# A change to a kernel

A Trainium2 kernel in Tile for eight cores. Each change is traced through the code before it is run; then its result is given, and at the end why.

## The kernel

This version passes the check below.

~~~python
import concourse.bass as bass
import concourse.tile as tile
from concourse import mybir
from concourse.masks import make_identity, make_upper_triangular
from concourse.kernels.custom_comms.mesh import tile_mesh_allgather_device
F32 = mybir.dt.float32
I32 = mybir.dt.int32
BF = mybir.dt.bfloat16
ACT = mybir.ActivationFunctionType
OP = mybir.AluOpType
D = 512
DI = 1024
NH = 16
HD = 64
DP = 2192
L = 1024
BLOCKS = [2, 2, 2, 2]
NB = len(BLOCKS)
NCH = max(BLOCKS)
BT = NCH * 128
EPS = 1e-5
LN2 = 0.6931471805599453
GROUPS = [list(range(8))]
def input_shard_spec():
    b = ("core_a", "core_b", "hbm")
    return {"L0_attn_x": (b, None, None), "L0_c": (b, None)}
def kernel(tc, ins, outs):
    nc = tc.nc
    out = outs[0]
    x_in = ins["L0_attn_x"]
    v, s, g, t = nc.vector, nc.scalar, nc.gpsimd, nc.tensor
    with (
        tc.sbuf_pool(name="const", bufs=1) as const,
        tc.sbuf_pool(name="work", bufs=2) as work,
        tc.sbuf_pool(name="small", bufs=2) as small,
        tc.psum_pool(name="psB", bufs=8) as psB,
        tc.tile_pool(name="dram", bufs=3, space=bass.MemoryType.DRAM) as dram,
    ):
        def B(shape=(128, 512), dt=F32):
            return psB.tile(list(shape), dt, name="B")
        def G2(shape, dt=BF):
            return work.tile(list(shape), dt, name="g2", bufs=8)
        def F2(shape, dt=BF):
            return work.tile(list(shape), dt, name="f2", bufs=6)
        def TH():
            return work.tile([128, 512], BF, name="th", bufs=4)
        cr4 = TH()[0:4, 0:128]
        nc.sync.dma_start(out=cr4, in_=ins["L0_c"][:, :].rearrange("o (k p) -> (o k) p", p=128))
        wm_view = ins["L0_wmod"][:, :].rearrange("(k p) n -> p k n", p=128)
        def load_wmod(i):
            w = work.tile([128, 4, 512], BF, name="raw", bufs=3)
            nc.sync.dma_start(out=w[:], in_=wm_view[:, :, i * 512:(i + 1) * 512])
            return w
        def load_x(c, name="xt"):
            xt = work.tile([128, D], BF, name=name, bufs=2 if name == "xt" else 1)
            nc.sync.dma_start(out=xt[:], in_=x_in[0, c * 128:(c + 1) * 128, :])
            return xt
        wm_pre = {1: load_wmod(1), 0: load_wmod(0)}
        x_pre = {c: load_x(c) for c in range(2)}
        vrow = TH()[0:40, 0:128]
        rows = ((0, ins["L0_attn_ln_w"][:, :].rearrange("l (k p) -> (l k) p", p=128)),
                (8, ins["L0_attn_ln_b"][:, :].rearrange("l (k p) -> (l k) p", p=128)),
                (16, ins["L0_attn_rms_w"][:, :].rearrange("l (k p) -> (l k) p", p=128)),
                (32, ins["L0_ffn_mu_r"][:].rearrange("(k p) -> k p", p=128)),
                (36, ins["L0_ffn_mu_k"][:].rearrange("(k p) -> k p", p=128)))
        for r0, ap in rows:
            nc.gpsimd.dma_start(out=vrow[r0:r0 + ap.shape[0]], in_=ap)
        rb = const.tile([128, 3, 2, NH], BF, name="rb")
        for i, n in enumerate(("dt_bias", "A_log", "D")):
            nc.gpsimd.dma_start(out=rb[:, i], in_=ins[f"L0_attn_{n}"][:, :].unsqueeze(0).to_broadcast([128, 2, NH]))
        wrow = TH()[0:18]
        nc.gpsimd.dma_start(out=wrow, in_=ins["L0_attn_conv_w"][:, :, :].rearrange("l (f p) q -> (l f) (p q)", p=128))
        crow = const.tile([128, 1152], BF, name="crow")
        v.memset(crow[:], 0.0)
        for l in range(2):
            nc.gpsimd.dma_start(out=crow[32 * l:32 * l + 1], in_=ins["L0_attn_conv_b"][l].unsqueeze(0))
        winT, woT = [], []
        for l in range(2):
            winT.append(const.tile([128, 4, DP], BF, name=f"winT{l}"))
            woT.append(const.tile([128, 8, D], BF, name=f"woT{l}"))
        wf = {n: const.tile([128, 4, D], BF, name=f"w{n}T") for n in "rkv"}
        nc.sync.dma_start_transpose(out=winT[0][:], in_=ins["L0_attn_in_proj_w"][0])
        nc.sync.dma_start_transpose(out=woT[0][:], in_=ins["L0_attn_out_proj_w"][0])
        def late_weights():
            nc.sync.dma_start_transpose(out=winT[1][:], in_=ins["L0_attn_in_proj_w"][1])
            nc.sync.dma_start_transpose(out=woT[1][:], in_=ins["L0_attn_out_proj_w"][1])
            for n in "krv":
                nc.sync.dma_start_transpose(out=wf[n][:], in_=ins[f"L0_ffn_W_{n}"][:, :])
        ident = const.tile([128, 128], BF, name="ident")
        make_identity(nc, ident[:])
        mhalf = const.tile([128, 1], F32, name="mhalf")
        v.memset(mhalf[:], -0.5)
        pc0 = B((128, 4), BF)
        t.transpose(pc0[:], cr4, ident[0:4, 0:4])
        cf = small.tile([128, 4], F32, name="cf")
        th0 = small.tile([128, 4], F32, name="cth")
        s.activation(th0[:], pc0[:], ACT.Tanh, scale=0.5)
        v.tensor_scalar(out=cf[:], in0=pc0[:], scalar1=0.5, scalar2=None, op0=OP.mult)
        csf = const.tile([128, 4], F32, name="csf")
        v.scalar_tensor_tensor(out=csf[:], in0=th0[:], scalar=1.0, in1=cf[:], op0=OP.add, op1=OP.mult)
        cs = const.tile([128, 3, 4], BF, name="cs")
        for i in range(3):
            v.tensor_copy(out=cs[:, i], in_=csf[:])
            if i < 2:
                v.tensor_tensor(out=csf[:], in0=csf[:], in1=cs[:, i], op=OP.subtract)
        def make_csb():
            res = []
            for i in range(3):
                pb = TH()
                v.tensor_copy(out=pb[:].rearrange("p (k m) -> p k m", k=4), in_=cs[:, i].unsqueeze(2).to_broadcast([128, 4, 128]))
                res.append(pb)
            return res
        csb = make_csb()
        def mod_row(i, csb):
            w = wm_pre.pop(i, None) or load_wmod(i)
            ps = B()
            for q in range(3):
                for k in range(4):
                    t.matmul(ps[:], csb[q][:, 128 * k:128 * k + 128], w[:, k, :], start=q + k == 0, stop=q + k == 5)
            return ps
        ca1 = const.tile([128, D], BF, name="ca1")
        v.tensor_scalar(out=ca1[:], in0=mod_row(1, csb)[:], scalar1=1.0, scalar2=None, op0=OP.add)
        sa = const.tile([128, D], BF, name="sa")
        v.tensor_copy(out=sa[:], in_=mod_row(0, csb)[:])
        pv0 = B((128, 40), BF)
        t.transpose(pv0[:], vrow, ident[0:40, 0:40])
        vcol = const.tile([128, 40], F32, name="vcol")
        v.tensor_copy(out=vcol[:], in_=pv0[:])
        lnw = [vcol[:, 0:4], vcol[:, 4:8]]
        lnb = [vcol[:, 8:12], vcol[:, 12:16]]
        rmsw = [vcol[:, 16:24], vcol[:, 24:32]]
        mur, muk = vcol[:, 32:36], vcol[:, 36:40]
        dtb, negA, diag, DI_ = [], [], [], []
        for l in range(2):
            dtb.append(rb[:, 0, l])
            na = const.tile([128, NH], F32, name=f"negA{l}")
            s.activation(na[:], rb[:, 1, l], ACT.Exp)
            v.tensor_scalar(out=na[:], in0=na[:], scalar1=-1.0, scalar2=None, op0=OP.mult)
            negA.append(na)
        U = const.tile([128, 128], F32, name="U")
        make_upper_triangular(nc, U[:], 1.0, True)
        ones = const.tile([128, 128], F32, name="ones")
        g.memset(ones[:], 1.0)
        Lt, Rt, C0t, C1t, Btt, Pt, Ft = [], [], [], [], [], [], []
        for i in range(3):
            lt = const.tile([99, NCH, 2, 128], BF, name=f"Lt{i}")
            if i == 0:
                g.memset(lt[:], 0.0)
                for q in range(2):
                    sl = lt[0:96, :, q, 64 * q:64 * q + 64]
                    g.affine_select(out=sl, in_=sl, compare_op=OP.is_ge, fill=-1e9, base=-32,
                                    pattern=[[0, NCH], [-1, 64]], channel_multiplier=1)
                g.memset(lt[0:32], 0.0)
                g.memset(lt[96:99], 1.0)
                for q, fill in enumerate((0.0, -1e9)):
                    sl = lt[96:99, :, :, 64 * q:64 * q + 64].rearrange("p c q s -> p (c q) s")
                    g.affine_select(out=sl, in_=sl, compare_op=OP.is_ge, fill=fill, base=1,
                                    pattern=[[0, 2 * NCH], [0, 64]], channel_multiplier=-1)
            else:
                g.tensor_copy(out=lt[:], in_=Lt[0][:])
            Lt.append(lt)
            c0 = const.tile([128, BT], BF, name=f"C0{i}")
            c1 = const.tile([128, BT], BF, name=f"C1{i}")
            g.memset(c0[64:128], 0.0)
            g.memset(c1[0:64], 0.0)
            C0t.append(c0)
            C1t.append(c1)
            Ft.append(const.tile([96, NCH, 128], BF, name=f"Ft{i}"))
        for i in range(2):
            rt = const.tile([99, NH, 128], BF, name=f"Rt{i}")
            if i == 0:
                g.memset(rt[:], 0.0)
                r2 = rt[0:96].rearrange("p h (q t) -> p (h q) t", q=2)
                g.affine_select(out=r2, in_=r2, compare_op=OP.not_equal, fill=1.0, base=-32,
                                pattern=[[0, 2 * NH], [-1, 64]], channel_multiplier=1)
                for p0 in (0, -16):
                    g.affine_select(out=rt[0:32], in_=rt[0:32], compare_op=OP.not_equal, fill=-1.0, base=p0,
                                    pattern=[[-1, NH], [0, 128]], channel_multiplier=1)
                g.memset(rt[96:99, :, 0:64], 1.0)
            else:
                g.tensor_copy(out=rt[:], in_=Rt[0][:])
            Rt.append(rt)
            bt = const.tile([128, 192], BF, name=f"Bt{i}")
            g.memset(bt[:], 0.0)
            Btt.append(bt)
            pt = const.tile([128, NCH, 4, 32], BF, name=f"Pt{i}")
            g.memset(pt[:], 0.0)
            Pt.append(pt)
        hot = []
        for l in range(2):
            o = const.tile([128, BT], BF, name=f"hot{l}")
            g.memset(o[:], 0.0)
            g.memset(o[32 * l:32 * l + 1], 1.0)
            hot.append(o)
        pw0 = B((128, 4, 18), BF)
        wr = wrow.rearrange("r (p q) -> r q p", q=4)
        for q in range(4):
            t.transpose(pw0[:, q, :], wr[:, q, :], ident[0:18, 0:18])
        cw = const.tile([128, 18, 4], BF, name="cw")
        v.tensor_scalar(out=cw[:], in0=pw0[:].rearrange("p q f -> p f q"), scalar1=0.5, scalar2=None, op0=OP.mult)
        def layer_consts(l, eng):
            cr = crow[32 * l:32 * l + 1]
            v.tensor_scalar(out=cr, in0=cr, scalar1=0.5, scalar2=None, op0=OP.mult)
            dg = const.tile([128, 36, 128], BF, name=f"diag{l}")
            wq = cw[:, 9 * l:9 * l + 9].rearrange("p f q -> p (f q)")
            for a in (32, 0, 8, 16, 24):
                b = min(a + 8, 36)
                eng.tensor_tensor(out=dg[:, a:b], in0=ident[:].unsqueeze(1).to_broadcast([128, b - a, 128]),
                                  in1=wq[:, a:b].unsqueeze(2).to_broadcast([128, b - a, 128]), op=OP.mult)
            diag.append(dg)
            di = const.tile([128, NH, 128], BF, name=f"DI{l}")
            for a in (0, 8):
                eng.tensor_tensor(out=di[:, a:a + 8], in0=ident[:].unsqueeze(1).to_broadcast([128, 8, 128]),
                                  in1=rb[:, 2, l, a:a + 8].unsqueeze(2).to_broadcast([128, 8, 128]), op=OP.mult)
            DI_.append(di)
        late = {}
        def late_mod():
            csb2 = make_csb()
            def gate(i, mul):
                ps = mod_row(i, csb2)
                sg = F2([128, D], F32)
                v.tensor_scalar(out=sg[:], in0=ps[:], scalar1=0.0, scalar2=2.0 * mul, op0=OP.is_ge, op1=OP.mult)
                v.tensor_scalar(out=sg[:], in0=sg[:], scalar1=-mul, scalar2=None, op0=OP.add)
                ab = F2([128, D], F32)
                s.activation(ab[:], ps[:], ACT.Abs)
                v.tensor_scalar(out=ab[:], in0=ab[:], scalar1=0.25, scalar2=None, op0=OP.max)
                o = const.tile([128, D], BF, name=f"gate{i}")
                v.tensor_tensor(out=o[:], in0=sg[:], in1=ab[:], op=OP.mult)
                return o
            late["ga"] = gate(2, 1.0)
            late["gb"] = gate(5, 0.5)
            ps = B()
            for j in range(8):
                if j % 4 == 0:
                    w = load_wmod(3 + j // 4)
                for k in range(4):
                    c0 = j % 4 * 128
                    t.matmul(ps[:, j:j + 1], w[:, k, c0:c0 + 128], cs[:, 0, k:k + 1], start=k == 0, stop=k == 3)
            sbc = const.tile([128, 8], F32, name="sbc")
            v.tensor_copy(out=sbc[:], in_=ps[:, 0:8])
            v.tensor_scalar(out=sbc[:, 4:8], in0=sbc[:, 4:8], scalar1=1.0, scalar2=None, op0=OP.add)
            late["sbc"] = sbc
        def fold_rms(l, eng):
            for k in range(8):
                eng.tensor_scalar(out=woT[l][:, k, :], in0=woT[l][:, k, :], scalar1=rmsw[l][:, k:k + 1], scalar2=None,
                                op0=OP.mult)
        def stats(src):
            st = small.tile([128, 6], F32, name="st", bufs=4)
            v.bn_stats(out=st[:], in_=src)
            mv = small.tile([128, 2], F32, name="mv", bufs=4)
            v.bn_aggr(out=mv[:], in_=st[:])
            rs = small.tile([128, 1], F32, name="rs", bufs=4)
            v.tensor_scalar(out=rs[:], in0=mv[:, 1:2], scalar1=EPS, scalar2=None, op0=OP.add)
            g.tensor_tensor(out=rs[:], in0=rs[:], in1=mhalf[:], op=OP.pow)
            return mv, rs
        def layernorm(src, dst):
            mv, rs = stats(src)
            v.tensor_scalar(out=dst, in0=src, scalar1=mv[:, 0:1], scalar2=rs[:], op0=OP.subtract, op1=OP.mult)
        hres = {}
        state = [[None, None], [None, None]]
        rawprev = [None, None]
        seq = [0]
        cseq = [0]
        def make_h0(c):
            hres[c] = work.tile([128, D], BF, name="h", bufs=6)
            xt = x_pre.pop(c, None) or load_x(c)
            mv, rs = stats(xt[:])
            h0 = F2([128, D], F32)
            v.scalar_tensor_tensor(out=h0[:], in0=xt[:], scalar=mv[:, 0:1], in1=ca1[:], op0=OP.subtract, op1=OP.mult)
            v.scalar_tensor_tensor(out=hres[c][:], in0=h0[:], scalar=rs[:], in1=sa[:], op0=OP.mult, op1=OP.add)
        def transposed(srcs, wcol, bcol, dst, off):
            n = len(srcs) * 128
            ps = B((128, 4, n), BF)
            for j, src in enumerate(srcs):
                for k in range(4):
                    t.transpose(ps[:, k, j * 128:(j + 1) * 128], src[:, k * 128:(k + 1) * 128], ident[:])
            for k in range(4):
                s.activation(dst[:, k, off:off + n], ps[:, k, :], ACT.Identity, scale=wcol[:, k:k + 1],
                             bias=bcol[:, k:k + 1])
        def mamba_head(l, b):
            W = winT[l]
            c_first = sum(BLOCKS[:b])
            nch = BLOCKS[b]
            bt_ = nch * 128
            bi = seq[0] % 3
            pi_ = seq[0] % 2
            seq[0] += 1
            hn = []
            for j in range(nch):
                c = c_first + j
                if l == 0:
                    make_h0(c)
                n = work.tile([128, D], BF, name="hn", bufs=2)
                layernorm(hres[c][:], n[:])
                hn.append(n)
            hT = work.tile([128, 4, bt_], BF, name="hT", bufs=3)
            transposed(hn, lnw[l], lnb[l], hT, 0)
            pdt = B((128, nch, NH))
            for j in range(nch):
                for k in range(4):
                    t.matmul(pdt[:, j, :], hT[:, k, j * 128:(j + 1) * 128], W[:, k, 2176:2192], start=k == 0, stop=k == 3)
            def sm(name):
                return small.tile([128, nch * NH], F32, name=name)
            def r3(ap):
                return ap.rearrange("p (c h) -> p c h", c=nch)
            X = sm("X")
            v.tensor_tensor(out=r3(X[:]), in0=pdt[:], in1=dtb[l].unsqueeze(1).to_broadcast([128, nch, NH]), op=OP.add)
            u = sm("u")
            v.scalar_tensor_tensor(out=u[:], in0=X[:], scalar=-1.0, in1=X[:], op0=OP.mult, op1=OP.min)
            s.activation(u[:], u[:], ACT.Exp)
            y0 = sm("y0")
            v.tensor_scalar(out=y0[:], in0=u[:], scalar1=-0.30685282, scalar2=1.0, op0=OP.mult, op1=OP.add)
            v.tensor_tensor(out=y0[:], in0=y0[:], in1=u[:], op=OP.mult)
            E0 = sm("E0")
            s.activation(E0[:], y0[:], ACT.Exp)
            den, num = sm("den"), sm("num")
            v.scalar_tensor_tensor(out=den[:], in0=u[:], scalar=1.0, in1=E0[:], op0=OP.add, op1=OP.add)
            v.scalar_tensor_tensor(out=num[:], in0=u[:], scalar=1.0, in1=E0[:], op0=OP.add, op1=OP.subtract)
            v.reciprocal(out=den[:], in_=den[:])
            v.tensor_tensor(out=num[:], in0=num[:], in1=den[:], op=OP.mult)
            v.scalar_tensor_tensor(out=y0[:], in0=num[:], scalar=2.0, in1=y0[:], op0=OP.mult, op1=OP.add)
            dt = sm("dt")
            v.scalar_tensor_tensor(out=dt[:], in0=X[:], scalar=0.0, in1=y0[:], op0=OP.max, op1=OP.add)
            a = sm("a")
            v.tensor_tensor(out=r3(a[:]), in0=r3(dt[:]), in1=negA[l][:].unsqueeze(1).to_broadcast([128, nch, NH]), op=OP.mult)
            ld = sm("ld")
            v.tensor_scalar(out=ld[:], in0=dt[:].bitcast(I32), scalar1=LN2 / 2 ** 23, scalar2=-(127 - 0.043) * LN2,
                            op0=OP.mult, op1=OP.add)
            E1 = sm("E0")
            s.activation(E1[:], ld[:], ACT.Exp)
            den, num = sm("den"), sm("num")
            v.tensor_tensor(out=den[:], in0=dt[:], in1=E1[:], op=OP.add)
            v.tensor_tensor(out=num[:], in0=dt[:], in1=E1[:], op=OP.subtract)
            v.reciprocal(out=den[:], in_=den[:])
            v.tensor_tensor(out=num[:], in0=num[:], in1=den[:], op=OP.mult)
            v.scalar_tensor_tensor(out=ld[:], in0=num[:], scalar=2.0, in1=ld[:], op0=OP.mult, op1=OP.add)
            pc = B((128, 2, nch, NH))
            t.matmul(pc[:, 0], U[:], r3(a[:]), start=True, stop=True)
            t.matmul(pc[:, 1], ones[:], r3(a[:]), start=True, stop=True)
            e = small.tile([128, nch, NH], F32, name="e", bufs=3)
            s.activation(e[:], pc[:, 0], ACT.Exp)
            dend = small.tile([128, nch, 8], F32, name="dend", bufs=3)
            s.activation(dend[0:64], pc[0:64, 1, :, 0:8], ACT.Exp)
            s.activation(dend[64:128], pc[64:128, 1, :, 8:16], ACT.Exp)
            cc = sm("cc")
            v.tensor_tensor(out=r3(cc[:]), in0=pc[:, 0], in1=r3(ld[:]), op=OP.subtract)
            P_ = Pt[pi_][:, 0:nch]
            v.tensor_copy(out=P_[:, :, 0, 0:NH], in_=r3(cc[:]))
            v.tensor_tensor(out=P_[:, :, 0, NH:32], in0=r3(cc[:]), in1=P_[:, :, 0, 0:NH], op=OP.subtract)
            v.tensor_copy(out=P_[:, :, 2, 0:NH], in_=pc[:, 0])
            v.tensor_tensor(out=P_[:, :, 2, NH:32], in0=pc[:, 0], in1=P_[:, :, 2, 0:NH], op=OP.subtract)
            wv = small.tile([128, nch, NH], F32, name="wv", bufs=3)
            v.tensor_tensor(out=wv[:], in0=pc[:, 1], in1=r3(cc[:]), op=OP.subtract)
            s.activation(wv[:], wv[:], ACT.Exp)
            pT = B((128, nch, 128), BF)
            for j in range(nch):
                t.transpose(pT[:, j, :], P_[:, j].rearrange("p q h -> p (q h)"), ident[:])
            Lc, Fc = Lt[bi], Ft[bi]
            v.tensor_copy(out=Lc[0:32, 0:nch], in_=pT[0:32].unsqueeze(2).to_broadcast([32, nch, 2, 128]))
            v.tensor_copy(out=Fc[64:96, 0:nch], in_=pT[64:96])
            return dict(W=W, hT=hT, bi=bi, e=e, dend=dend, wv=wv, c_first=c_first, nch=nch, bt_=bt_)
        def mamba_mid(l, ctx):
            W, hT, bi, nch, bt_ = ctx["W"], ctx["hT"], ctx["bi"], ctx["nch"], ctx["bt_"]
            raw = work.tile([128, 9, 3 + BT], BF, name="raw", bufs=3)
            if rawprev[l] is None:
                g.memset(raw[:, :, 0:3], 0.0)
            else:
                rp, o = rawprev[l]
                g.tensor_copy(out=raw[:, :, 0:3], in_=rp[:, :, o:o + 3])
            rawprev[l] = (raw, bt_)
            for f0 in (8, 0, 2, 4, 6):
                nf = 1 if f0 == 8 else 2
                ps = B((128, nf, bt_))
                for f in range(nf):
                    for k in range(4):
                        o = DI + (f0 + f) * 128
                        t.matmul(ps[:, f, :], W[:, k, o:o + 128], hT[:, k, :], start=k == 0, stop=k == 3)
                s.copy(out=raw[:, f0:f0 + nf, 3:3 + bt_], in_=ps[:])
            pb = B((128, bt_))
            t.matmul(pb[:], crow[:, 1024:1152], hot[l][:, 0:bt_], start=True, stop=False)
            for k in range(4):
                t.matmul(pb[:], diag[l][:, 32 + k, :], raw[:, 8, k:k + bt_], start=False, stop=k == 3)
            tb = work.tile([128, bt_], BF, name="tb", bufs=1)
            s.activation(tb[:], pb[:], ACT.Tanh)
            BC = work.tile([128, bt_], BF, name="BC", bufs=3)
            v.scalar_tensor_tensor(out=BC[:], in0=tb[:], scalar=1.0, in1=pb[:], op0=OP.add, op1=OP.mult)
            C0, C1 = C0t[bi], C1t[bi]
            nc.sync.dma_start(out=C0[0:64, 0:bt_], in_=BC[64:128])
            g.tensor_copy(out=C1[64:128, 0:bt_], in_=BC[64:128])
            ctx.update(raw=raw, BC=BC, C0=C0, C1=C1)
        def mamba_chunk(l, ctx, j):
                W, hT, e, dend, wv, raw, BC, C0, C1 = (ctx[n] for n in ("W", "hT", "e", "dend", "wv", "raw", "BC", "C0", "C1"))
                Lc, Fc = Lt[ctx["bi"]], Ft[ctx["bi"]]
                c = ctx["c_first"] + j
                ci = cseq[0] % 2
                cseq[0] += 1
                sl = slice(j * 128, (j + 1) * 128)
                Rc = Rt[ci]
                nc.sync.dma_start(out=Rc[96:98].rearrange("o h t -> o (h t)"), in_=Fc[64:96, j, :])
                xs = work.tile([128, NH, HD], BF, name="xs", bufs=3)
                xs2 = xs[:].rearrange("p h d -> p (h d)")
                for n in range(2):
                    px = B()
                    t.matmul(px[:], hot[l][:, 0:128], crow[:, n * 512:(n + 1) * 512], start=True, stop=False)
                    for f in range(4):
                        for k in range(4):
                            t.matmul(px[:, f * 128:(f + 1) * 128], raw[:, 4 * n + f, j * 128 + k:j * 128 + k + 128],
                                     diag[l][:, (4 * n + f) * 4 + k, :], start=False, stop=(k == 3 and f == 3))
                    tx = TH()
                    s.activation(tx[:], px[:], ACT.Tanh)
                    v.scalar_tensor_tensor(out=xs2[:, n * 512:(n + 1) * 512], in0=tx[:], scalar=1.0, in1=px[:], op0=OP.add, op1=OP.mult)
                pg = B((128, 128))
                t.matmul(pg[:], BC[:, sl], C0[:, sl], start=True, stop=True)
                G = work.tile([128, 128], BF, name="G")
                s.copy(out=G[:], in_=pg[:])
                M = []
                for n in range(2):
                    m = G2([128, 8, 128])
                    for q in range(2):
                        pe = B((128, 8, 64))
                        t.matmul(pe[:], Lc[:, j, q, :], Rc[:, 8 * n:8 * n + 8, 64 * q:64 * q + 64], start=True, stop=True)
                        s.activation(m[:, :, 64 * q:64 * q + 64], pe[:], ACT.Exp)
                    v.tensor_tensor(out=m[:], in0=m[:], in1=G[:].unsqueeze(1).to_broadcast([128, 8, 128]), op=OP.mult)
                    M.append(m)
                Sf, Sb = state[l]
                t1 = None
                if c > 0:
                    t1 = G2([128, NH, HD])
                    for n, Cn in enumerate((C0, C1)):
                        pi = B((128, 8, HD))
                        t.matmul(pi[:].rearrange("p h d -> p (h d)"), Cn[:, sl], Sb[:], start=True, stop=True)
                        v.tensor_tensor(out=t1[:, 8 * n:8 * n + 8], in0=pi[:],
                                        in1=e[:, j, 8 * n:8 * n + 8].unsqueeze(2).to_broadcast([128, 8, HD]), op=OP.mult)
                if c < 7:
                    xw = G2([128, NH, HD])
                    g.tensor_tensor(out=xw[:], in0=xs[:], in1=wv[:, j, :].unsqueeze(2).to_broadcast([128, NH, HD]), op=OP.mult)
                    pbt = B((128, 128), BF)
                    t.transpose(pbt[:], BC[:, sl], ident[:])
                    Bt = Btt[ci]
                    v.tensor_copy(out=Bt[:, 64:128], in_=pbt[:, 0:HD])
                    pst = B()
                    t.matmul(pst[:], Bt[:, 64:192], xw[:, 0:8, :].rearrange("p h d -> p (h d)"), start=True, stop=False)
                    t.matmul(pst[:], Bt[:, 0:128], xw[:, 8:16, :].rearrange("p h d -> p (h d)"), start=False, stop=True)
                    if c == 0:
                        Sf = const.tile([128, 512], F32, name=f"S{l}")
                        v.tensor_copy(out=Sf[:], in_=pst[:])
                    else:
                        g.tensor_tensor(out=Sf[:].rearrange("p (h d) -> p h d", h=8), in0=Sf[:].rearrange("p (h d) -> p h d", h=8),
                                        in1=dend[:, j, :].unsqueeze(2).to_broadcast([128, 8, HD]), op=OP.mult)
                        v.tensor_tensor(out=Sf[:], in0=Sf[:], in1=pst[:], op=OP.add)
                    Sb = work.tile([128, 512], BF, name="Sb", bufs=3)
                    s.copy(out=Sb[:], in_=Sf[:])
                    state[l] = [Sf, Sb]
                sz = work.tile([128, DI], BF, name="sz", bufs=2)
                for n in range(2):
                    pz = B()
                    for k in range(4):
                        t.matmul(pz[:], hT[:, k, sl], W[:, k, n * 512:(n + 1) * 512], start=k == 0, stop=k == 3)
                    tz = TH()
                    s.activation(tz[:], pz[:], ACT.Tanh, scale=0.5)
                    v.scalar_tensor_tensor(out=sz[:, n * 512:(n + 1) * 512], in0=tz[:], scalar=1.0, in1=pz[:], op0=OP.add, op1=OP.mult)
                for n in range(2):
                    py = B()
                    for h in range(8):
                        t.matmul(py[:, h * HD:(h + 1) * HD], DI_[l][:, 8 * n + h, :], xs[:, 8 * n + h, :], start=h == 0, stop=False)
                    if t1 is not None:
                        t.matmul(py[:], ident[:], t1[:, 8 * n:8 * n + 8, :].rearrange("p h d -> p (h d)"), start=False, stop=False)
                    for h in range(8):
                        t.matmul(py[:, h * HD:(h + 1) * HD], M[n][:, h, :], xs[:, 8 * n + h, :], start=False, stop=h == 7)
                    hs = slice(n * 512, (n + 1) * 512)
                    v.tensor_tensor(out=sz[:, hs], in0=py[:], in1=sz[:, hs], op=OP.mult)
                sq = G2([128, DI])
                ss = small.tile([128, 1], F32, name="ss", bufs=3)
                s.activation(sq[:], sz[:], ACT.Square, accum_out=ss[:])
                g.tensor_scalar(out=ss[:], in0=ss[:], scalar1=1.0 / DI, scalar2=4 * EPS, op0=OP.mult, op1=OP.add)
                g.tensor_tensor(out=ss[:], in0=ss[:], in1=mhalf[:], op=OP.pow)
                pyt = B((128, 8, 128), BF)
                for k in range(8):
                    t.transpose(pyt[:, k, :], sz[:, k * 128:(k + 1) * 128], ident[:])
                yT = G2([128, 8, 128])
                v.tensor_copy(out=yT[:], in_=pyt[:])
                po = B()
                for k in range(8):
                    t.matmul(po[:], yT[:, k, :], woT[l][:, k, :], start=k == 0, stop=k == 7)
                v.scalar_tensor_tensor(out=hres[c][:], in0=po[:], scalar=ss[:], in1=hres[c][:], op0=OP.mult, op1=OP.add)
        fprev = [None]
        def ffn(b):
            nch = BLOCKS[b]
            bt_ = nch * 128
            c_first = sum(BLOCKS[:b])
            hn, x1 = [], []
            for j in range(nch):
                c = c_first + j
                h = F2([128, D], F32)
                x1.append(h)
                g.tensor_tensor(out=h[:], in0=hres[c][:], in1=late["ga"][:], op=OP.mult)
                g.tensor_tensor(out=h[:], in0=h[:], in1=load_x(c, "xf")[:], op=OP.add)
                n = work.tile([128, D], BF, name="hn", bufs=2)
                layernorm(h[:], n[:])
                hn.append(n)
            fT = work.tile([128, 4, 2 + bt_], BF, name="fT")
            if fprev[0] is None:
                g.memset(fT[:, :, 0:2], 0.0)
            else:
                fp, o = fprev[0]
                g.tensor_copy(out=fT[:, :, 0:2], in_=fp[:, :, o:o + 2])
            fprev[0] = (fT, bt_)
            sbc = late["sbc"]
            transposed(hn, sbc[:, 4:8], sbc[:, 0:4], fT, 2)
            dl = F2([128, 4, bt_])
            g.tensor_tensor(out=dl[:], in0=fT[:, :, 2:2 + bt_], in1=fT[:, :, 1:1 + bt_], op=OP.subtract)
            mix = []
            for mu in (muk, mur):
                m = F2([128, 4, bt_])
                for k in range(4):
                    v.scalar_tensor_tensor(out=m[:, k, :], in0=dl[:, k, :], scalar=mu[:, k:k + 1], in1=fT[:, k, 1:1 + bt_],
                                           op0=OP.mult, op1=OP.add)
                mix.append(m)
            xk, xr = mix
            ka = F2([128, 4, bt_])
            for m2 in range(2):
                pk = B((128, 2, bt_))
                for mm in range(2):
                    for k in range(4):
                        o = (m2 * 2 + mm) * 128
                        t.matmul(pk[:, mm, :], wf["k"][:, k, o:o + 128], xk[:, k, :], start=k == 0, stop=k == 3)
                s.activation(ka[:, m2 * 2:m2 * 2 + 2, :], pk[:], ACT.Relu)
            g.tensor_tensor(out=ka[:], in0=ka[:], in1=ka[:], op=OP.mult)
            for j in range(nch):
                c = c_first + j
                sl = slice(j * 128, (j + 1) * 128)
                pr = B()
                for k in range(4):
                    t.matmul(pr[:], xr[:, k, sl], wf["r"][:, k, :], start=k == 0, stop=k == 3)
                tr = TH()
                s.activation(tr[:], pr[:], ACT.Tanh, scale=0.5)
                pv = B()
                for k in range(4):
                    t.matmul(pv[:], ka[:, k, sl], wf["v"][:, k, :], start=k == 0, stop=k == 3)
                rv = F2([128, D], F32)
                v.scalar_tensor_tensor(out=rv[:], in0=tr[:], scalar=1.0, in1=pv[:], op0=OP.add, op1=OP.mult)
                g.tensor_tensor(out=rv[:], in0=rv[:], in1=late["gb"][:], op=OP.mult)
                o = work.tile([128, D], BF, name="o")
                g.tensor_tensor(out=o[:], in0=rv[:], in1=x1[j][:], op=OP.add)
                allo = dram.tile([8, 128, D], BF, name="allo")
                tile_mesh_allgather_device(tc, allo[:], o[:], "R P F -> S R P F", replica_groups=GROUPS)
                nc.sync.dma_start(out=out[:, c * 128:(c + 1) * 128, :], in_=allo[:])
        H = {(0, 0): mamba_head(0, 0)}
        layer_consts(0, v)
        mamba_mid(0, H[0, 0])
        late_weights()
        for st in range(NB + 2):
            if 0 <= st - 2 < NB:
                ffn(st - 2)
            if 0 <= st - 1 < NB:
                H[1, st - 1] = mamba_head(1, st - 1)
            if st + 1 < NB:
                H[0, st + 1] = mamba_head(0, st + 1)
            if st == 0:
                fold_rms(0, v)
                layer_consts(1, g)
                fold_rms(1, g)
                late_mod()
            if 0 <= st - 1 < NB:
                mamba_mid(1, H[1, st - 1])
            for j in range(NCH):
                if 0 <= st - 1 < NB and j < BLOCKS[st - 1]:
                    mamba_chunk(1, H[1, st - 1], j)
                if st < NB and j < BLOCKS[st]:
                    mamba_chunk(0, H[0, st], j)
            if st + 1 < NB:
                mamba_mid(0, H[0, st + 1])
~~~

## The check

Each version is built for the chip and then run in the instruction-level simulator with its race detector on. The run must end, and the outputs must be finite and agree with the reference within bounds. A version can fail by a data race, a semaphore race, a deadlock, NaN or inf, wrong values, a read of memory that it has not written, or a refusal by the build. The simulator fills memory that was never written with NaN and refuses most reads of bytes that still belong to an earlier tile. Tile gives a tile its slot at its first write; tiles of one tag take their slots in the order in which the code first writes them, while other ready work may be reordered; a deadlock over slots is found when the kernel is built.

## Change 1, to the kernel above

~~~diff
--- before.py
+++ after.py
@@ -39,9 +39,9 @@
         def B(shape=(128, 512), dt=F32):
             return psB.tile(list(shape), dt, name="B")
         def G2(shape, dt=BF):
-            return work.tile(list(shape), dt, name="g2", bufs=8)
+            return work.tile(list(shape), dt, name="g2", bufs=9)
         def F2(shape, dt=BF):
-            return work.tile(list(shape), dt, name="f2", bufs=6)
+            return work.tile(list(shape), dt, name="f2", bufs=7)
         def TH():
             return work.tile([128, 512], BF, name="th", bufs=4)
         cr4 = TH()[0:4, 0:128]
@@ -52,7 +52,7 @@
             nc.sync.dma_start(out=w[:], in_=wm_view[:, :, i * 512:(i + 1) * 512])
             return w
         def load_x(c, name="xt"):
-            xt = work.tile([128, D], BF, name=name, bufs=2 if name == "xt" else 1)
+            xt = work.tile([128, D], BF, name=name, bufs=2)
             nc.sync.dma_start(out=xt[:], in_=x_in[0, c * 128:(c + 1) * 128, :])
             return xt
         wm_pre = {1: load_wmod(1), 0: load_wmod(0)}
@@ -64,12 +64,12 @@
                 (32, ins["L0_ffn_mu_r"][:].rearrange("(k p) -> k p", p=128)),
                 (36, ins["L0_ffn_mu_k"][:].rearrange("(k p) -> k p", p=128)))
         for r0, ap in rows:
-            nc.gpsimd.dma_start(out=vrow[r0:r0 + ap.shape[0]], in_=ap)
+            nc.sync.dma_start(out=vrow[r0:r0 + ap.shape[0]], in_=ap)
         rb = const.tile([128, 3, 2, NH], BF, name="rb")
         for i, n in enumerate(("dt_bias", "A_log", "D")):
-            nc.gpsimd.dma_start(out=rb[:, i], in_=ins[f"L0_attn_{n}"][:, :].unsqueeze(0).to_broadcast([128, 2, NH]))
+            nc.scalar.dma_start(out=rb[:, i], in_=ins[f"L0_attn_{n}"][:, :].unsqueeze(0).to_broadcast([128, 2, NH]))
         wrow = TH()[0:18]
-        nc.gpsimd.dma_start(out=wrow, in_=ins["L0_attn_conv_w"][:, :, :].rearrange("l (f p) q -> (l f) (p q)", p=128))
+        nc.scalar.dma_start(out=wrow, in_=ins["L0_attn_conv_w"][:, :, :].rearrange("l (f p) q -> (l f) (p q)", p=128))
         crow = const.tile([128, 1152], BF, name="crow")
         v.memset(crow[:], 0.0)
         for l in range(2):
@@ -79,7 +79,8 @@
             winT.append(const.tile([128, 4, DP], BF, name=f"winT{l}"))
             woT.append(const.tile([128, 8, D], BF, name=f"woT{l}"))
         wf = {n: const.tile([128, 4, D], BF, name=f"w{n}T") for n in "rkv"}
-        nc.sync.dma_start_transpose(out=winT[0][:], in_=ins["L0_attn_in_proj_w"][0])
+        for a, b in ((2176, 2192), (1024, 1600), (1600, 2176), (0, 1024)):
+            nc.sync.dma_start_transpose(out=winT[0][:, :, a:b], in_=ins["L0_attn_in_proj_w"][0, a:b, :])
         nc.sync.dma_start_transpose(out=woT[0][:], in_=ins["L0_attn_out_proj_w"][0])
         def late_weights():
             nc.sync.dma_start_transpose(out=winT[1][:], in_=ins["L0_attn_in_proj_w"][1])
@@ -130,7 +131,7 @@
         lnb = [vcol[:, 8:12], vcol[:, 12:16]]
         rmsw = [vcol[:, 16:24], vcol[:, 24:32]]
         mur, muk = vcol[:, 32:36], vcol[:, 36:40]
-        dtb, negA, diag, DI_ = [], [], [], []
+        dtb, negA, diag = [], [], []
         for l in range(2):
             dtb.append(rb[:, 0, l])
             na = const.tile([128, NH], F32, name=f"negA{l}")
@@ -208,11 +209,6 @@
                 eng.tensor_tensor(out=dg[:, a:b], in0=ident[:].unsqueeze(1).to_broadcast([128, b - a, 128]),
                                   in1=wq[:, a:b].unsqueeze(2).to_broadcast([128, b - a, 128]), op=OP.mult)
             diag.append(dg)
-            di = const.tile([128, NH, 128], BF, name=f"DI{l}")
-            for a in (0, 8):
-                eng.tensor_tensor(out=di[:, a:a + 8], in0=ident[:].unsqueeze(1).to_broadcast([128, 8, 128]),
-                                  in1=rb[:, 2, l, a:a + 8].unsqueeze(2).to_broadcast([128, 8, 128]), op=OP.mult)
-            DI_.append(di)
         late = {}
         def late_mod():
             csb2 = make_csb()
@@ -262,7 +258,7 @@
         seq = [0]
         cseq = [0]
         def make_h0(c):
-            hres[c] = work.tile([128, D], BF, name="h", bufs=6)
+            hres[c] = work.tile([128, D], BF, name="h", bufs=8)
             xt = x_pre.pop(c, None) or load_x(c)
             mv, rs = stats(xt[:])
             h0 = F2([128, D], F32)
@@ -451,6 +447,8 @@
                     Sb = work.tile([128, 512], BF, name="Sb", bufs=3)
                     s.copy(out=Sb[:], in_=Sf[:])
                     state[l] = [Sf, Sb]
+                xd = G2([128, NH, HD])
+                g.tensor_tensor(out=xd[:], in0=xs[:], in1=rb[:, 2, l].unsqueeze(2).to_broadcast([128, NH, HD]), op=OP.mult)
                 sz = work.tile([128, DI], BF, name="sz", bufs=2)
                 for n in range(2):
                     pz = B()
@@ -461,8 +459,7 @@
                     v.scalar_tensor_tensor(out=sz[:, n * 512:(n + 1) * 512], in0=tz[:], scalar=1.0, in1=pz[:], op0=OP.add, op1=OP.mult)
                 for n in range(2):
                     py = B()
-                    for h in range(8):
-                        t.matmul(py[:, h * HD:(h + 1) * HD], DI_[l][:, 8 * n + h, :], xs[:, 8 * n + h, :], start=h == 0, stop=False)
+                    t.matmul(py[:], ident[:], xd[:, 8 * n:8 * n + 8, :].rearrange("p h d -> p (h d)"), start=True, stop=False)
                     if t1 is not None:
                         t.matmul(py[:], ident[:], t1[:, 8 * n:8 * n + 8, :].rearrange("p h d -> p (h d)"), start=False, stop=False)
                     for h in range(8):
@@ -548,25 +545,25 @@
         H = {(0, 0): mamba_head(0, 0)}
         layer_consts(0, v)
         mamba_mid(0, H[0, 0])
-        late_weights()
+        fold_rms(0, v)
         for st in range(NB + 2):
-            if 0 <= st - 2 < NB:
-                ffn(st - 2)
             if 0 <= st - 1 < NB:
                 H[1, st - 1] = mamba_head(1, st - 1)
             if st + 1 < NB:
                 H[0, st + 1] = mamba_head(0, st + 1)
+            if 0 <= st - 1 < NB:
+                mamba_mid(1, H[1, st - 1])
+            for j in range(NCH):
+                if st < NB and j < BLOCKS[st]:
+                    mamba_chunk(0, H[0, st], j)
+                if 0 <= st - 1 < NB and j < BLOCKS[st - 1]:
+                    mamba_chunk(1, H[1, st - 1], j)
+            if st + 1 < NB:
+                mamba_mid(0, H[0, st + 1])
+            if 0 <= st - 2 < NB:
+                ffn(st - 2)
             if st == 0:
-                fold_rms(0, v)
+                late_weights()
                 layer_consts(1, g)
                 fold_rms(1, g)
                 late_mod()
-            if 0 <= st - 1 < NB:
-                mamba_mid(1, H[1, st - 1])
-            for j in range(NCH):
-                if 0 <= st - 1 < NB and j < BLOCKS[st - 1]:
-                    mamba_chunk(1, H[1, st - 1], j)
-                if st < NB and j < BLOCKS[st]:
-                    mamba_chunk(0, H[0, st], j)
-            if st + 1 < NB:
-                mamba_mid(0, H[0, st + 1])
~~~

### Trace

1. The diff in order.
   - Tag `g2` goes 8→9, `f2` 6→7, `xf` 1→2, and `h` 6→8.
   - The five `vrow` DMAs move to `nc.sync`. The three `rb` DMAs and the `wrow` DMA move to `nc.scalar`.
   - The `winT[0]` transpose is cut into four column ranges.
   - `DI_` and its tiles go.
   - A new `xd` (tag `g2`) is made on GpSimd from `xs` and `rb[:, 2, l]`. One identity matmul per half replaces eight diagonal ones.
   - The schedule: `fold_rms(0, v)` moves before the loop. `late_weights`, `layer_consts(1, g)`, `fold_rms(1, g)` and `late_mod` move to the end of st 0. `ffn` moves to the end of a trip. Layer 0's chunk now precedes layer 1's.

2. Space. `g2` is 8·128·2 = 2048 B, so +2048. `f2` is 2048 B, so +2048. `xf` adds 1024 and `h` adds 2·1024 = 2048. The sum is 7168 B per partition. The removed `DI0` and `DI1` were 16·128·2 = 4096 B each, 8192 B in all. The net is −1024 B, so the kernel shrinks.

3. Moved DMAs: does any of them cast? The Trainium skill's DMA page makes a casting DMA GpSimd-only. The printed lines do not give the dtypes of `ln_w`, `dt_bias` or `conv_w`. The inputs loaded to BF tiles by `nc.sync` in the passing version (`L0_c`, `L0_wmod`, `L0_attn_x`) and the transposed weights are 2-byte, which points to uniform bf16. A float32 parameter among the moved ones would be refused, and that residue stays open. The shapes are legal: the source broadcast in `rb` repeats the source only, and `vrow` rows 0–39 are still all written (8+8+16+4+4).

4. Transpose pieces. The ranges 2176–2192, 1024–1600, 1600–2176 and 0–1024 have lengths 16, 576, 576, 1024, which sum to 2192 with no gap. All are multiples of 16. The start bytes are 4352, 2048, 3200 and 0, all multiples of 32. The source `[0, a:b, :]` is [n, 512] and the target is [128, 4, n] with middle step `DP`, the same step as in the whole tile. The pieces stay on one queue (SP), so no second transposing stream arises.

5. `xd`. Who writes `rb[:, 2, l]`? The third loop DMA (`D`) fills [128, 2, NH] before any chunk. `xs` is written by the two `scalar_tensor_tensor` halves. All operands are in SBUF, so GpSimd may read them; the broadcast has the shape that `xw` uses. The neighbour on GpSimd is `xw` or the `Sf` scaling, neither of which writes `xs`. Semaphores follow from tile accesses.

6. Accumulation in `py`. The first matmul now has `start=True` over all 512 columns, clearing the bank's bits and setting every column. `t1` adds with `start=False`, then eight `M` matmuls add per 64 columns, with `stop` at h == 7. For c = 0, `t1` is None and the group goes from `xd` straight to `M`. The PSUM page's rule is met: only the first matmul clears. The value `ident·xd` equals D·x rounded to bf16, one extra rounding of about 2^-9 on one term, comparable to that of the other bf16 products.

7. Slots of `g2`. One chunk writes m0, m1, t1, xw, xd, sq, yT: seven at most. Could chunk n+1's m0 hold a slot that chunk n needs? First writes follow code order, so chunk n's yT is placed before it, and every release hangs on work of the same chunk. Nine slots suffice.

8. Slots of `f2` in `ffn`. x1 (2), dl, xk, xr, ka are six, and rv is a seventh; dl is free after the mixes. `make_h0` and `gate` hold one or two each. No cycle.

9. Slots of `raw` (3), the tightest.
   - The order is w1, w0, raw00; at st 0 raw01 takes a freed weight slot and copies from raw00. Then come w2, w5, w3, w4 in `late_mod`, with raw01 live and raw00 done: two slots serve four short tiles.
   - A strict round robin would put w3 on raw01's slot, and raw01 lives until raw02, which comes later. The same rule would have put w3 on raw00's slot in the unchanged order, also held by a later raw01, and that version builds. Slots come from a free pool, so this closes.
   - st 1: raw10 with raw01, then raw02 copies from raw01: three live. st 2: raw11 copies from raw10 while raw02 is live: three. raw03 copies from raw02 with raw11: three. It fits.

10. Slots of `th` and the others. `late_mod` holds three `csb` tiles after the chunks of st 0, and those chunks' `tx` and `tz` end on their own reads. `hT` has three: at st 2 those of (0,2), (1,1), (0,3), with (1,0) finished in st 1. `BC` has the same three or fewer. `Sb` has layer 0 old, layer 0 new and layer 1: three. `h` has eight slots for eight chunks, so no reuse at all.

11. Order of values.
    - `fold_rms(0, v)` follows `woT[0]`'s transpose and `vcol`, and precedes chunk (0,0).
    - `winT[1]`, `woT[1]`, `diag[1]` and crow row 32 are written at the end of st 0, and `mamba_head(1, 0)` reads at st 1.
    - `crow` row 32 is read unscaled by layer 0's matmuls but against `hot[0]` zeros; the rewrite is a tracked access.
    - `late` is filled in st 0; `ffn(0)` reads at st 2.
    - Head (1, st−1) reads `hres` after chunk (0, st−1) of the previous trip. `ffn(st−2)` at st reads after chunk (1, st−2) at st−1. The last is st 5, `ffn(3)`, after chunk (1,3) at st 4.

12. Shared constants `Lt`, `C0t`, `Rt`. Head order gives bi 0, 1, 2, 0, 1, 2, 0, 1. At st 1 head (0,2) takes 0, whose user (0,0) finished in st 0. At st 2, (1,1) takes 1 after (0,1) and (0,3) takes 2 after (1,0). `Rt` alternates by `cseq`, now with layer 0 first; each DMA into rows 96–97 waits on the previous reader as a tile access.

13. Weighing. Nothing traced fails on any schedule. The riskiest new access is the GpSimd read of `rb[:, 2, l]` for `xd`, closed by the `D` DMA into `rb[:, i]` ahead of every chunk. The open remainders are unprinted dtypes on the HWDGE DMAs and the strided transpose target, either of which would be a build refusal. The forecast is a pass.

Verdict before the run: it passes the check (chance of passing: 86 in 100).

### Result

The version passed the check.

## Why change 1 passed

A near version deadlocked:

~~~text
concourse.bass_interp.DeadlockException: Deadlock detected!
Tile xf_3089 (needed by I-3090, InstDMACopy from kernel.py::56) is waiting for a slot of tag 'xf' (without tag= or offset=, a tile's tag is its name) of pool 'work' (bufs=1); all of that tag's slots are held by xf_3075.
Tile h_2176 (needed by I-2188, InstTensorScalarPtr from kernel.py::271) is waiting for a slot of tag 'h' (without tag= or offset=, a tile's tag is its name) of pool 'work' (bufs=6); all of that tag's slots are held by h_1193, h_1215, h_288, h_308, h_483, h_505.
If the tiles on a line above must be live at the same time, raise bufs= for their tag or give some of them another tag.
[cut]
~~~

From that version to this one (the hunks that bear on the fault; 5 others are left out):

~~~diff
--- before.py
+++ after.py
@@ -53,5 +53,5 @@
             return w
         def load_x(c, name="xt"):
-            xt = work.tile([128, D], BF, name=name, bufs=2 if name == "xt" else 1)
+            xt = work.tile([128, D], BF, name=name, bufs=2)
             nc.sync.dma_start(out=xt[:], in_=x_in[0, c * 128:(c + 1) * 128, :])
             return xt
@@ -264,5 +259,5 @@
         cseq = [0]
         def make_h0(c):
-            hres[c] = work.tile([128, D], BF, name="h", bufs=6)
+            hres[c] = work.tile([128, D], BF, name="h", bufs=8)
             xt = x_pre.pop(c, None) or load_x(c)
             mv, rs = stats(xt[:])
~~~

The easiest place to break is the `h` tag. Code and message decide it: a tile gets its slot only when one is free, and tiles of one tag are first written in code order. With `ffn(st - 2)` at the end of a trip, `mamba_head(0, 3)` at st 2 calls `make_h0(6)` while chunks 0 to 5 are still unread by any `ffn`, so six tiles are live and two more are needed. `bufs=8` gives each of the eight chunks its own slot.

The near version kept `bufs=6`. Its message shows `h_2176` waiting on six holders, numbered lower and in three pairs, as three heads write them: chunk 6 against chunks 0 to 5. The `xf` tiles of `ffn` bear higher numbers than `h_2176`, so `ffn(0)` stood after that head there too. `ffn(0)` cannot slip ahead: `layernorm(hres[6])` cannot write its `st` tile, chunk 7's `st` comes after it, so chunk 7's `h0` in tag `f2` is never written, and `ffn`'s `h = F2(...)`, later in that tag, waits too. That `ffn` multiply is the read that frees chunk 0's tile.

The `xf` line is likely a consequence: `xf_3075` keeps its slot until the add that reads it, and that add also needs `ffn`'s unwritten `h = F2(...)`. Neither `bufs=2` for `xf` alone nor `bufs=8` for `h` alone was run. In the kernel before the change `ffn` stood ahead of both heads, so six slots covered the live chunks.

On a chip. No chip run of this version is shown, and a pass in the simulator leaves that open.

The trace in hindsight. The forecast was right. Step 10 decided it: "`h` has eight slots for eight chunks, so no reuse at all" is the line that removes the wait, though it does not count the six live chunks that the moved `ffn` leaves. Step 13 instead named the `rb[:, 2, l]` read as riskiest, and `xf` was only summed for space. No step's conclusion is false; step 5 names `xw` or the `Sf` scaling as the neighbour on GpSimd, but chunk 7 skips `if c < 7` and makes neither. Step 3 rested on dtypes that are not printed, and step 4 on the strided transpose target; the run settles both for the build and the simulator. The raw and bi counts in steps 9 and 12 recount as stated.

To carry over. When a consumer is moved later in a software-pipelined trip, count how many tiles of each tag are now live before its read, and follow the other tags' first-write order to see whether that consumer could still run ahead.
